# A change to a kernel

A Trainium2 kernel in raw Bass. Each change is traced through the code before it is run; then its result is given, and at the end why.

## The inputs

From the reference program:

~~~python
kernel_name = 'mk_conv_preact_d2_conv_nchw256_r4_b4fd0d'
~~~

The reference program's inputs, by name, type and shape:

~~~text
x: float32 [8, 64, 24, 24]
L0_conv_w_off: float32 [128, 64, 3, 3]
L0_conv_gamma: float32 [64]
L0_conv_beta: float32 [64]
L0_conv_w_pw: float32 [64, 64]
L1_conv_w1: float32 [8, 64]
L1_conv_b1: float32 [8]
L1_conv_w2: float32 [64, 8]
L1_conv_b2: float32 [64]
~~~

## The kernel

This version passes the check below. Parts that the changes do not touch are left out, as marked.

~~~python
import concourse.bass as bass
from concourse import mybir
from contextlib import ExitStack
def deform_conv_then_covariance_attention(nc, x, w_off, gamma, beta, w_pw, w1, b1, w2, b2, out):
    f32 = mybir.dt.float32
    i32 = mybir.dt.int32
    u32 = mybir.dt.uint32
    ALU = mybir.AluOpType
    ACT = mybir.ActivationFunctionType
    AXX = mybir.AxisListType.X
    MAX = bass.bass_isa.ReduceOp.max
    P = 128
    B, C, H, W = x.shape
    HID = w1.shape[0]
    T = B // 2
    PIX = H * W
    HH = H // 2
    Q = HH * W
    GR = W + 4
    GN = GR * GR
    GW = GR * (GR + 1)
    MR, MC = HH + 2, W + 2
    NP = HH // 2
    BANK = 512
    TP = Q // 3
    UNITS = 3 * T
    MAGIC = 1.5 * 2.0 ** 23
    ITERS = 5
    OUT_DVE = (0, 2)
    OUT_ACT = (1, 3)
    EPS = 1e-5
    HALF_BITS = 0x3F000000
    STATS = 6
    EARLY = range(1, 3)
    x_pair = x.rearrange("(t par) c h w -> (par c) t (h w)", par=2)
    out_pair = out.rearrange("(t par) c h w -> (par c) t (h w)", par=2)
    w_off_rows = w_off.rearrange("(c par) i kh kw -> par c (i kh kw)", par=2)
    ctx = ExitStack()
    with ctx:
        def sb(name, shape, dt=f32):
            return ctx.enter_context(nc.sbuf_tensor(name, shape, dt))
        def sem(name):
            return ctx.enter_context(nc.semaphore(name))
        xp_ = sb("x_pairs", [P, T, PIX])
        gmap = sb("gmap", [P, B, GW])
        hmap = sb("hmap", [P, B, MR, GR])
        wn = sb("w_off_natural", [P, C * 9])
        wt = sb("w_off_taps", [P, 6, P])
        wpn = sb("w_pw_natural", [P, P])
        wpt = sb("w_pw_blocks", [P, P])
        w1n = sb("w1_natural", [HID, 2, C])
        w1t = sb("w1_t", [P, HID])
        w2n = sb("w2_natural", [P, HID])
        w2t = sb("w2_t", [HID, P])
        gb = sb("gamma_beta", [P, 2])
        b1s = sb("b1_col", [HID, 1])
        b2s = sb("b2_col", [P, 1])
        ident = sb("ident", [P, P])
        lane = sb("lane", [P, 32])
# ... lines 60 to 91 left out
        zero = sb("zero", [P, 1])
        count = sb("far_count", [P, 1])
        rstd_offset = sb("rstd_times_offset", [P, T])
        most = sb("far_images_and_places_beyond_two", [1, 1])
# ... lines 96 to 117 left out
        slval = sb("slot_value", [P, 1])
        sums = sb("bn_sums", [P, 2, 2])
        mom = sb("bn_moments", [P, 2])
        g2 = sb("bn_channel", [P, 2])
        bnv = sb("bn_scalars", [P, 4])
        xr = sb("relu_out", [P, B, Q])
        x1 = sb("x1", [P, B, Q])
        xmean = sb("minus_x_mean", [P, T])
        xt = sb("x1_t", [TP, UNITS, 2, P])
        rsum = sb("relu_sums", [P, B])
        srn = sb("sum_rows", [B, C])
        sapart = sb("sum_rows_apart", [B, B, C])
        mc = sb("x1_mean", [P, T])
        dev2 = sb("mean_deviation_squared", [P, T])
        dprod = sb("diagonal_products", [P, T, C])
        dsum = sb("second_moments", [P, T])
        q3 = sb("gn2_moment", [P, T])
        v3 = sb("gn2_var", [P, T])
        sd3 = sb("gn2_std", [P, T])
        rhs3 = sb("rstd_diagonals_and_shares", [P, T * C + T])
        vals = sb("rstd_and_mean_offset", [P, 2, T])
        tr = sb("trace", [P, T])
        rtr = sb("one_over_trace", [P, T])
        snorm = sb("sqrt_norm", [P, T])
        S = sb("ns_s", [P, T, C])
        X = sb("ns_u_and_factor", [P, T, 1 + C])
        vv = sb("pooled", [P, 2, T])
        hd = sb("hidden", [HID, 2, T])
        att = sb("attention", [P, T])
        ar = sb("attention_rstd", [P, T])
        s1 = sb("out_scale", [P, T])
        c1 = sb("out_shift", [P, T])
        yo = sb("result", [P, B, Q])
        gmap_d = nc.dram_tensor("gmap_scratch", [B * C, GN], f32).ap()
        off_d = nc.dram_tensor("offset_scratch", [P * B * Q, 2], f32).ap()
        off_dv = off_d.rearrange("(p b q) k -> p b (q k)", p=P, b=B)
        ps = ctx.enter_context(nc.psum_tensor("ps", [P, 8, BANK], f32))
        pstat = ps[:, 4, :]
        NS_BANK = (2, 6, 7, 3)
        Q_DVE, Q_ACT = (0, 2), (1, 3)
        XT_BANK = (0, 1, 2, 3, 5, 6)
        XT_ACT = (1, 3, 5)
        NAT_BANK = (5, 0, 1)
        pcov = ps[:, 7, 0:T * C].rearrange("p (t c) -> p t c", c=C)
        prow = ps[:, 3, 0:T * C].rearrange("p (t c) -> p t c", c=C)
        ptrace = ps[:, 3, T * C:T * C + T]
        places = pstat[:, 224:224 + Q]
        x_in = [sem(f"x_tile_in_{t}") for t in range(T)]
        w_in = sem("w_off_in")
        small_in = sem("small_inputs_in")
        wpn_zero = sem("w_pw_zeroed")
        pool_steps = sem("pool_steps")
        dve_steps = sem("dve_steps")
# ... lines 171 to 252 left out
        rtr_ok = sem("traces_ready")
        nat_ps = sem("x1_in_psum")
        nat_ok = sem("x1_ready")
        sn_ok = sem("sqrt_norm_ready")
        first_s_ok = sem("ns_first_s_ready")
        t_ok = sem("ns_factor_ready")
        q_ps = sem("ns_factor_squared_in_psum")
        q_ok = [sem(f"ns_factor_squared_ready_{k}") for k in range(2)]
# ... lines 261 to 263 left out
        vec_ps = sem("ns_vector_in_psum")
        vec_ok = sem("ns_vector_ready")
        hid_ps = sem("hidden_in_psum")
        hid_ok = sem("hidden_ready")
        att_ps = sem("attention_in_psum")
        rstd_offset_ok = sem("rstd_times_offset_ready")
        out_scale_ok = sem("out_scale_ready")
        att_ok = sem("attention_ready")
        yo_ok = [sem(f"result_ready_{k}") for k in range(2)]
        out_done = sem("result_in_dram")
        class Steps:
            def __init__(self, eng, s, base=0, carrier=None):
                self.eng, self.s, self.base, self.n, self.carrier = eng, s, base, 0, carrier
            def then(self, ins):
                self.n = self.n + 1
                ins.then_inc(self.s, 1)
            def wait(self):
                self.eng.wait_ge(self.s, self.base + self.n)
                if self.carrier is not None:
                    self.eng.sem_inc(self.carrier, 1)
            def link(self, ins):
                self.then(ins)
                self.wait()
        def interior(b, p0, r0, c0):
            return gmap[p0:p0 + C, b, 0:GN].rearrange("p (r k) -> p r k", k=GR)[:, r0:r0 + H, c0:c0 + W]
        def conv_window(image_map, first, pairs):
            win = image_map[:, first:first + 2 * GR * pairs].rearrange("p (m k) -> p m k", k=2 * GR)
            return win[:, :, 0:2 * (GR - 2)].rearrange("p m (a k) -> p m a k", a=2)[:, :, :, 0:W]
        def windows(ap, n, step):
            return bass.AP(ap.tensor, ap.offset, [list(ap.ap[0]), [step, n]] + [list(d) for d in ap.ap[1:]])
        def level(t):
            return ps[:, NS_BANK[t], 0:1 + C]
        def rows(ap):
            return ap.rearrange("p (r k) -> p r k", k=W)
        def rows3(ap):
            return ap.rearrange("p d (r k) -> p d r k", k=W)
# ... lines 300 to 303 left out
        def x_unit(u, first, cols):
            at = 2 * P * (u % 2) + first
            return ps[0:TP, XT_BANK[u // 2], at:at + cols]
        def xt_group(g):
            return xt[:, 2 * g:2 * g + 2].rearrange("p u h c -> p (u h c)"), ps[0:TP, XT_BANK[g], 0:4 * P]
        yot, x1t = (ap[:].rearrange("p (t a) q -> p t (a q)", a=2) for ap in (yo, x1))
        block = ctx.enter_context(nc.Block())
        @block.sync
        def _(sp):
            sp.dma_start(xp_[:, 0, :], x_pair[:, 0, :]).then_inc(x_in[0], 16)
            sp.wait_ge(x_in[0], 16)
            for t in range(1, T):
                sp.dma_start(xp_[:, t, :], x_pair[:, t, :]).then_inc(x_in[t], 16)
            def copy_half_map(b):
                for hh in range(2):
                    first = GR * (1 + HH * hh) + 1
                    sp.dma_start(hmap[C * hh:C * hh + C, b].rearrange("p r k -> p (r k)"),
                                 gmap[0:C, b, first:first + MR * GR]).then_inc(half_map_in[b], 16)
            def save_map(b):
                sp.dma_start(gmap_d[bass.ds(b * C, C), :], gmap[0:C, b, 0:GN]).then_inc(gmap_saved, 16)
            def save_offsets(b):
                sp.wait_ge(off_ok, b + 1)
                sp.dma_start(off_dv[:, b, :], off[:, b].rearrange("p q k -> p (q k)")).then_inc(off_saved, 16)
            sp.wait_ge(gm_ok, 1)
            copy_half_map(0)
            for b in range(1, B):
                sp.wait_ge(gm_ok, b + 1)
                sp.dma_start(gmap[C:P, b, 0:GN - GR], gmap[0:C, b, GR:GN]).then_inc(shifted_in[b], 16)
                copy_half_map(b)
                save_map(b - 1)
                if b > 1:
                    save_offsets(b - 2)
            save_map(B - 1)
            for b in range(B - 2, B):
                save_offsets(b)
            for k in range(T // 2):
                for engine, ts in enumerate((OUT_DVE, OUT_ACT)):
                    sp.wait_ge(yo_ok[engine], k + 1)
                    sp.dma_start(out_pair[:, ts[k], :], yot[:, ts[k], :]).then_inc(out_done, 16)
            sp.wait_ge(gmap_saved, 16 * B)
            sp.wait_ge(off_saved, 16 * B)
            sp.wait_ge(out_done, 16 * T)
        @block.gpsimd
        def _(pool):
            steps = Steps(pool, pool_steps)
            nc.gpsimd.memset(gmap[:, :, 0:2 * GR + 2], 0.0).then_inc(maps_zero, 1)
            nc.gpsimd.memset(gmap[:, :, (H + 1) * GR + 2:GW], 0.0).then_inc(maps_zero, 1)
            nc.gpsimd.memset(windows(gmap[:, :, 3 * GR - 2:3 * GR + 2], H - 1, GR), 0.0).then_inc(maps_zero, 1)
            whole = dict(allow_small_or_imprecise_dtypes=True)
            steps.link(nc.gpsimd.iota(iotaq[:], [[1, B * Q]], base=0, channel_multiplier=0, **whole))
            steps.link(nc.gpsimd.iota(iotag[:], [[1, W]], base=1, channel_multiplier=0, **whole))
            steps.link(nc.gpsimd.iota(f_row0[:], [[0, 1]], base=-1, channel_multiplier=B * Q, **whole))
            steps.link(nc.gpsimd.iota(rowcol0[:, 1:2], [[0, 1]], base=1, channel_multiplier=0, **whole))
            for hh in range(2):
                half = slice(C * hh, C * hh + C)
                steps.link(nc.gpsimd.iota(chan[half], [[0, 1]], base=0, channel_multiplier=1, **whole))
                steps.link(nc.gpsimd.iota(rowcol0[half, 0:1], [[0, 1]], base=1 + HH * hh, channel_multiplier=0,
                                          **whole))
            steps.link(nc.gpsimd.memset(blockones[:], 0.0))
            for par in range(2):
                steps.link(nc.gpsimd.memset(blockones[C * par:C * par + C, C * par:C * par + C], 1.0))
            steps.link(nc.gpsimd.iota(weight64[:], [[C, B]], base=0, channel_multiplier=0, **whole))
            pool.sem_inc(positions_ok, 1)
            pool.wait_ge(wpn_zero, 1)
            for hh in range(2):
                half = slice(C * hh, C * hh + C)
                pool.dma_start(wpn[half, half], w_pw).then_inc(small_in, 16)
                pool.dma_start(w1n[:, hh, :], w1).then_inc(small_in, 16)
                pool.dma_start(w2n[half, :], w2).then_inc(small_in, 16)
                pool.dma_start(gb[half, 0:1], gamma.rearrange("(c k) -> c k", k=1)).then_inc(small_in, 16)
                pool.dma_start(gb[half, 1:2], beta.rearrange("(c k) -> c k", k=1)).then_inc(small_in, 16)
                pool.dma_start(b2s[half, :], b2.rearrange("(c k) -> c k", k=1)).then_inc(small_in, 16)
            pool.dma_start(b1s[:], b1.rearrange("(c k) -> c k", k=1)).then_inc(small_in, 16)
            nc.gpsimd.tensor_scalar(row_bias, rowcol0[:, 0:1], 1.0, -0.5 - 0.5 / W, ALU.mult,
# ... lines 378 to 382 left out
            def gather_map():
                nc.gpsimd.indirect_dma_start(slm[:].rearrange("p r k -> p (r k)"), None, gmap_d,
                                             bass.IndirectOffsetOnAxis(gidx[:, 1:2], 0)).then_inc(slot_map_in, 16)
            def gather_offset():
                nc.gpsimd.indirect_dma_start(slo[:], None, off_d, bass.IndirectOffsetOnAxis(gidx[:, 0:1], 0)
                                             ).then_inc(slot_off_in, 16)
# ... lines 389 to 401 left out
            with nc.gpsimd.If(more > HALF_BITS):
                pool.wait_ge(count_ok, 1)
                nc.gpsimd.partition_all_reduce(rounds_max[:], count[:], P, MAX).then_inc(rounds_max_ok, 1)
                pool.wait_ge(rounds_ok, 1)
                rounds = nc.gpsimd.value_load(mosti[0:1, :])
# ... lines 407 to 412 left out
        def _(act):
            for par in range(2):
                act.dma_start(wn[C * par:C * par + C, :], w_off_rows[par]).then_inc(w_in, 16)
            def gn1_std(g, t0, t1):
                act.wait_ge(gn1_v, g)
                nc.scalar.activation(v1[:, t0:t1], v1[:, t0:t1], ACT.Sqrt, bias=eps[:]).then_inc(gn1_sd, 1)
            def normalised(b):
                t, src = b // 2, slice(C * (b % 2), C * (b % 2) + C)
                full = xp_[src, t, :].rearrange("p (r k) -> p r k", k=W)
                return full, dict(func=ACT.Identity, bias=nb1[src, t:t + 1], scale=r1[src, t:t + 1])
            def fill_gmap(b):
                if b == 0:
                    act.wait_ge(maps_zero, 3)
                full, gn = normalised(b)
                nc.scalar.activation(interior(b, 0, 2, 2), full, **gn).then_inc(gm_ok, 1)
            def left_differences(b, par):
                act.wait_ge(dx_ok, b + 1)
                if b >= 2:
                    act.wait_ge(image_done, b)
                nc.scalar.copy(rows3(hrow[:, par]), windows(dx[:, par, 0:HH, 0:W], 3, MC - 1)).then_inc(left_ok, 1)
                if b >= 2:
                    act.wait_ge(along, 4 * (b - 2) + 4)
                nc.scalar.copy(rows(mrow[:, par]), hmap[:, b, 0:HH, 1:1 + W]).then_inc(above_ok, 1)
            def positive_parts(b, par):
                act.wait_ge(conv_ok, b + 1)
                if b >= 2:
                    act.wait_ge(chosen, 2 * (b - 2) + 2)
                kq = ps[:, 2 * par:2 * par + 2, 0:Q].rearrange("p a (m k) -> p k a m", k=2)
                nc.scalar.activation(pos[:, par].rearrange("p k (a m) -> p k a m", a=2), kq,
                                     ACT.Relu).then_inc(pos_ok, 1)
            def save_offsets(b, par):
                flat = off[:, b].rearrange("p q k -> p (q k)")
                nc.scalar.copy(flat.rearrange("p (k n) -> p k n", k=2),
                               ps[:, 2 * par:2 * par + 2, 0:Q]).then_inc(off_ok, 1)
            def abs_parts(b, par):
                act.wait_ge(off_ok, b + 1)
                if b >= 2:
                    act.wait_ge(across, 2 * (b - 2) + 2)
                nc.scalar.activation(ab[:, par], off[:, b].rearrange("p q k -> p k q"), ACT.Abs).then_inc(abs_ok, 1)
            def far_mask(b):
                act.wait_ge(far_ok, b + 1)
                nc.scalar.activation(mask[:, b], far[:, b], ACT.Relu, bias=neg1[:],
                                     accum_out=excess[:, b:b + 1]).then_inc(mask_ok, 1)
            gn1_std(1, 0, 1)
# ... lines 457 to 488 left out
            nc.scalar.copy(wpt[:], ps[:, 7, 0:P])
            nc.scalar.copy(w1t[:], ps[:, 7, P:P + HID])
            nc.scalar.copy(w2t[:], ps[0:HID, 7, 2 * P:3 * P]).then_inc(wready, 1)
            nc.scalar.activation(xmean[:], mv1[:, :, 0], ACT.Identity, scale=-1.0).then_inc(act_steps, 1)
            act.wait_ge(act_steps, 1)
            def center_x(t):
                nc.scalar.activation(xp_[:, t], xp_[:, t], ACT.Identity, bias=xmean[:, t:t + 1]).then_inc(xc_ok, 1)
            for t in range(2):
                center_x(t)
# ... lines 498 to 502 left out
            slot_steps = Steps(act, place_steps)
            slot_steps.then(nc.scalar.activation(in_half, place, ACT.Identity, bias=row_bias, scale=1.0 / W))
            slot_steps.link(nc.scalar.activation(at_W, place, ACT.Identity, bias=column_bias))
            slot_steps.link(nc.scalar.activation(first_row, in_half, ACT.Identity, bias=magic))
            slot_steps.link(nc.scalar.activation(slrc[:, 0:1], first_row, ACT.Identity, bias=minus_magic))
            nc.scalar.activation(slrc[:, 1:2], slrc[:, 0:1], ACT.Identity, bias=at_W,
                                 scale=-float(W)).then_inc(place_ok, 1)
            act.wait_ge(counts_ps, 1)
            nc.scalar.activation(mostrow[:], ps[0:1, 7, 0:P], ACT.Relu, bias=minus_two[0:1],
                                 accum_out=most[:]).then_inc(most_ok, 1)
            def sum_of_squares(g, b0, b1):
                act.wait_ge(zeroed, g + 1)
                nc.scalar.activation(x1[:, b0:b1], xd[:, b0:b1], ACT.Square,
                                     accum_out=sums[:, g, 1:2]).then_inc(sums_ok, 1)
            sum_of_squares(0, 0, STATS)
# ... lines 518 to 520 left out
            for k in range(2):
                last = nc.scalar.activation(stent[:, k], iotag[:], ACT.Abs, bias=slrc[:, k:k + 1], scale=-1.0)
            last.then_inc(act_steps, 1)
            act.wait_ge(act_steps, 2)
            nc.scalar.activation(stent[:], stent[:], ACT.Relu, bias=1.0, scale=-1.0).then_inc(tents_ok, 1)
            center_x(3)
            sum_of_squares(1, STATS, B)
            act.wait_ge(bn_v, 1)
            nc.scalar.activation(bnv[:, 0:1], bnv[:, 0:1], ACT.Sqrt, bias=eps[:], scale=-1.0).then_inc(bn_sd, 1)
            act.wait_ge(bn_ok, 1)
            for n, (b0, b1) in enumerate(((0, 1), (1, 2), (2, 4), (4, 6), (6, 8))):
                act.wait_ge(slot_put, n + 1)
                nc.scalar.activation(xr[:, b0:b1, :], xd[:, b0:b1, :], ACT.Relu, bias=bnv[:, 3:4],
                                     scale=bnv[:, 1:2]).then_inc(xr_ok, 1)
            for g in XT_ACT:
                act.wait_ge(pw_ok, g + 1)
                nc.scalar.copy(*xt_group(g)).then_inc(xt_act, 1)
            def copy_natural(j):
                act.wait_ge(nat_ps, j + 1)
                nc.scalar.activation(x1[:, j], ps[:, NAT_BANK[j % 3], 0:Q], ACT.Identity,
                                     bias=mv1[:, j // 2, 0:1]).then_inc(nat_ok, 1)
            for j in range(2):
                copy_natural(j)
            act.wait_ge(gn2_vps, 1)
            nc.scalar.activation(sd3[:], pstat[:, 48:48 + T], ACT.Sqrt, bias=eps[:], scale=0.5).then_inc(gn2_sd, 1)
            for j in range(2, 4):
                copy_natural(j)
            act.wait_ge(rtr_ok, 1)
            nc.scalar.activation(snorm[:], tr[:], ACT.Sqrt, scale=1.0 / PIX).then_inc(sn_ok, 1)
            nc.scalar.preload_act_table(ACT.Sigmoid)
            for k in range(ITERS - 1):
                for n, t in enumerate(Q_ACT):
                    act.wait_ge(q_ps, T * k + t + 1)
                    nc.scalar.copy(X[:, t], level(t)).then_inc(q_ok[1], 1)
                if k < ITERS - 2:
                    for t in range(T):
                        act.wait_ge(t_ok, T * (k + 1) + t + 1)
                        if k == 0:
                            act.wait_ge(u_ok, t + 1)
                        nc.scalar.copy(S[:, t], level(t)[:, 1:1 + C]).then_inc(s_ok, 1)
                if k in (1, 2):
                    copy_natural(3 + k)
            for j in range(6, B):
                copy_natural(j)
            act.wait_ge(hid_ps, 1)
            nc.scalar.activation(hd[:], pstat[0:HID, 256:256 + B].rearrange("p (a n) -> p a n", a=2), ACT.Relu,
                                 bias=b1s[:]).then_inc(hid_ok, 1)
            act.wait_ge(att_ps, 1)
            for par in range(2):
                h = slice(C * par, C * par + C)
                last = nc.scalar.activation(att[h], pstat[h, 320 + T * par:320 + T * par + T], ACT.Sigmoid, bias=b2s[h])
            last.then_inc(att_ok, 1)
            act.wait_ge(out_scale_ok, 1)
            for t in OUT_ACT:
                nc.scalar.activation(yot[:, t], x1t[:, t], ACT.Identity, bias=c1[:, t:t + 1],
                                     scale=s1[:, t:t + 1]).then_inc(yo_ok[1], 1)
        @block.tensor
        def _(pe):
            mm = nc.tensor.matmul
            def stay_busy(n, bank):
                for _ in range(n):
                    mm(ps[:, bank, 0:P], ident[:], ident[:], start=True, stop=True)
            def gn1_group(g, t0, t1):
                pe.wait_ge(gn1_mv, g)
                n = 2 * (t1 - t0)
                rhs = mv1[:, t0:t1, :].rearrange("p t k -> p (t k)")
                mm(pstat[:, 2 * t0:2 * t0 + n], pairm[:], rhs, start=True, stop=True).then_inc(gn1_ps, 1)
            pe.wait_ge(ones_ok, 1)
            for n in (2, 2, 2, 2, 1):
                mm(ps[:, 7, 0:n * P], ones[:], windows(ones[:], n, 0), start=True, stop=True)
            pe.wait_ge(consts, 1)
            pe.wait_ge(mats, 1)
            gn1_group(1, 0, 1)
            pe.wait_ge(w_in, 32)
            taps = wn[:].rearrange("p (i k) -> p k i", k=9)
            def tap_to(rows, bank, at, k):
                return mm(ps[rows, bank, P * at:P * at + P], taps[:, k, :], ident[:], start=True, stop=True)
            lower, upper = slice(0, C), slice(C, P)
            for at, (first, second) in enumerate(((0, 3), (1, 4), (2, 5), (6, 6), (7, 7), (8, 8))):
                tap_to(lower, 5 + at // 3, at % 3, first)
                last = tap_to(upper, 5 + at // 3, at % 3, second)
                if at % 3 == 2:
                    last.then_inc(wtrans, 1)
            def conv(b, par, between=None):
# ... lines 605 to 610 left out
                def tile(par_out, chunk, rows, slot, first, start, stop):
                    out = slice(C * par_out, C * par_out + C)
                    at = first + 2 * GR * (NP * chunk + 1 - par_out)
                    return mm(ps[out, 2 * par + chunk, 0:Q], wt[rows, slot, out], conv_window(gmap[rows, b], at, NP),
                              start=start, stop=stop)
                for kx in range(3):
                    for chunk in range(2):
                        for par_out in range(2):
                            tile(par_out, chunk, slice(0, P), kx, kx + 2, start=(kx == 0), stop=False)
                if between is not None:
                    between()
                    pe.wait_ge(singles_ok, 1)
                for kx in range(3):
                    for par_out in range(2):
                        for chunk in range(2):
                            last = tile(par_out, chunk, slice(C * chunk, C * chunk + C), 3 + kx,
                                        (2 - chunk) * GR + kx + 2, start=False, stop=(kx == 2))
                last.then_inc(conv_ok, 1)
# ... lines 629 to 634 left out
            nc.tensor.transpose(ps[:, 7, 0:P], wpn[:], ident[:])
            nc.tensor.transpose(ps[:, 7, P:P + HID], w1n[:].rearrange("p a n -> p (a n)"), ident[0:HID, 0:HID])
            nc.tensor.transpose(ps[0:HID, 7, 2 * P:3 * P], w2n[:], ident[:]).then_inc(wtrans, 1)
            def start_unit(u):
                t, k = divmod(u, 3)
                pe.wait_ge(xc_ok, t + 1)
                for hh in range(2):
                    at = Q * hh + TP * k
                    mm(x_unit(u, P * hh, P), xp_[:, t, at:at + TP], ident[:], start=(u % 2 == 0 and hh == 0), stop=False)
            def finish_group(g):
                units = range(2 * g, 2 * g + 2)
                for u, par in [(u, par) for par in range(2) for u in units] if g == 0 else [
                        (u, par) for u in units for par in range(2)]:
                    t, k = divmod(u, 3)
                    pe.wait_ge(xr_ok, t + 2 if t else par + 1)
                    out = x_unit(u, 0, 2 * P).rearrange("p (h a c) -> p a h c", h=2, a=2)[:, par]
                    last = mm(out, xr[:, 2 * t + par, TP * k:TP * k + TP], wpt[:], start=False,
                              stop=(u % 2 == 1 and par == 1))
                last.then_inc(pw_ok, 1)
            pe.wait_ge(halfs_ok, 1)
            for b in range(B - 1):
                pe.wait_ge(mask_ok, b + 1)
                last = mm(places, ident[:], mask[:, b, :], start=(b == 0), stop=(b == B - 2))
            last.then_inc(places_ps, 1)
            pe.wait_ge(wready, 1)
            pe.wait_ge(counts_ok, 1)
            for k in range(3):
                last = mm(ps[0:1, 7, 0:P], counts[:, k:k + 1], ident[:], start=(k == 0), stop=(k == 2))
            last.then_inc(counts_ps, 1)
            pe.wait_ge(off_ok, B)
            for u in range(6):
                start_unit(u)
            pe.wait_ge(most_ok, 1)
            pe.wait_ge(slot_off_in, 16)
            for u in range(6, UNITS):
                start_unit(u)
            pe.wait_ge(bn_mv, 1)
            mm(pstat[:, 32:34], halfs[:], mom[:], start=True, stop=True).then_inc(bn_ps, 1)
            stay_busy(9, 7)
            def covariance(t):
                group = (3 * t + 2) // 2
                pe.wait_ge(xt_act, sum(g <= group for g in XT_ACT))
                pe.wait_ge(xt_dve, sum(g <= group for g in range(len(XT_BANK)) if g not in XT_ACT))
                for k in range(3):
                    for hh in range(2):
                        for par in range(2):
                            m = xt[:, 3 * t + k, hh, C * par:C * par + C]
                            last = mm(pcov[C * par:C * par + C, t], m, m, start=(t == 0 and k == 0 and hh == 0),
                                      stop=(t == T - 1 and k == 2 and hh == 1))
                return last
            def remove_means(t):
                pe.wait_ge(apart_ok, 1)
                for par in range(2):
                    mm(pcov[C * par:C * par + C, t], sapart[:, 2 * t + par], srn[:], start=False, stop=False)
            def natural(j):
                if j >= 3:
                    pe.wait_ge(nat_ok, j - 2)
                t, hh = divmod(j, 2)
                for k in range(3):
                    last = nc.tensor.transpose(ps[:, NAT_BANK[j % 3], TP * k:TP * k + TP], xt[:, 3 * t + k, hh],
                                               ident[0:TP, 0:TP])
                last.then_inc(nat_ps, 1)
            for g in range(3):
                finish_group(g)
            covariance(0)
            finish_group(3)
            covariance(1)
            finish_group(4)
            pe.wait_ge(wst_ok, 1)
            pe.wait_ge(rs_ok, T)
            mm(pstat[0:B, 64:64 + C], rsum[:], wst[:], start=True, stop=True)
            for par in range(2):
                last = mm(pstat[C * par:C * par + C, 52:52 + T], wst[:], rsum[:, par:B:2], start=True, stop=True)
            last.then_inc(sums_ps, 1)
            finish_group(5)
            covariance(2)
            pe.wait_ge(mc_ok, 1)
            mm(pstat[:, 56:56 + T], pairm[:], mc[:], start=True, stop=True).then_inc(gm_ps, 1)
            for t in range(T):
                remove_means(t)
            covariance(3).then_inc(cov_ps, 1)
            natural(0)
            natural(1)
            stay_busy(2, 2)
            pe.wait_ge(gn2_q, 1)
            mm(pstat[:, 48:48 + T], pairm[:], q3[:], start=True, stop=True).then_inc(gn2_vps, 1)
            natural(2)
            natural(3)
            stay_busy(3, 2)
            pe.wait_ge(rhs3_ok, 1)
            mm(ps[:, 3, 0:T * C + T], blockones[:], rhs3[:], start=True, stop=True).then_inc(row_ps, 1)
            natural(4)
            natural(5)
            stay_busy(3, 2)
            factor, square, with_u = X[:, :, 1:1 + C], X[:, :, 1:1 + C], X[:]
            def products(t, out, left, right):
                for par in range(2):
                    h = slice(C * par, C * par + C)
                    last = mm(out[h], left[h, t], right[h, t], start=True, stop=True)
                return last
            for k in range(ITERS - 1):
                for t in range(T):
                    pe.wait_ge(t_ok, T * k + t + 1)
                    if k == 1:
                        pe.wait_ge(u_ok, t + 1)
                    if k:
                        pe.wait_ge(s_ok, T * (k - 1) + t + 1)
                    products(t, level(t), factor, with_u).then_inc(q_ps, 1)
                for t in range(T):
                    pe.wait_ge(q_ok[t % 2], 2 * k + t // 2 + 1)
                    if k:
                        products(t, level(t)[:, 1:1 + C], S, square).then_inc(s_ps, 1)
                    else:
                        products(t, level(t), S, with_u).then_inc(s_ps, 1)
            natural(6)
            pe.wait_ge(t_ok, T * ITERS)
            for t in range(T):
                for par in range(2):
                    h = slice(C * par, C * par + C)
                    last = mm(pstat[h, 216 + t:217 + t], factor[h, t], X[h, t, 0:1], start=True, stop=True)
            last.then_inc(vec_ps, 1)
            natural(7)
            pe.wait_ge(vec_ok, 1)
            mm(pstat[0:HID, 256:256 + B], w1t[:], vv[:].rearrange("p a n -> p (a n)"), start=True,
               stop=True).then_inc(hid_ps, 1)
            pe.wait_ge(hid_ok, 1)
            mm(pstat[:, 320:320 + B], w2t[:], hd[:].rearrange("p a n -> p (a n)"), start=True,
               stop=True).then_inc(att_ps, 1)
        @block.vector
        def _(dve):
            v = nc.vector
            steps = Steps(dve, dve_steps)
            link, then, wait = steps.link, steps.then, steps.wait
            v.memset(ones[:], 1.0).then_inc(ones_ok, 1)
            for j in range(32):
                last = v.memset(lane[:, j:j + 1], float(j))
            then(last)
            v.memset(eps[:], EPS)
            then(v.memset(ident[:], 0.0))
            wait()
            link(v.transpose(lanet[:], lane[:]))
            for q in range(0, P, 32):
                blk = slice(q, q + 32)
                last = v.tensor_tensor(ident[blk, blk], lane[blk], lanet[blk], ALU.is_equal)
            last.then_inc(consts, 1)
            def later_constants():
                v.memset(wpn[:], 0.0).then_inc(wpn_zero, 1)
                v.memset(vv[:], 0.0)
                v.memset(X[:, :, 0:1], 1.0)
                v.memset(zero[:], 0.0)
                v.memset(neg1[:], -1.0).then_inc(image_done, 1)
            def over(m, k):
                g = m[:].rearrange("p (g k) -> p g k", k=k)
                return [g[:, :, j:j + 1].broadcast_to([P, P // k, k]) for j in range(k)]
            dve.wait_ge(consts, 1)
            v.tensor_tensor(pairm[:].rearrange("p (g k) -> p g k", k=2), *over(ident, 2), ALU.add).then_inc(mats, 1)
            def sum_of_halves():
                idh = ident[:].rearrange("p (h c) -> p h c", h=2)
                h0, h1 = (idh[:, j:j + 1, :].broadcast_to([P, 2, C]) for j in range(2))
                v.tensor_tensor(halfs[:].rearrange("p (h c) -> p h c", h=2), h0, h1, ALU.add).then_inc(halfs_ok, 1)
            def late_constants():
                link(v.tensor_tensor(id64[:], ident[:, 0:C], ident[:, C:P], ALU.add))
                then(v.tensor_scalar(id15[:], id64[:], 1.5, None, ALU.mult))
                dve.wait_ge(wready, 1)
                v.tensor_tensor(wst[:], wpt[:, 0:C], wpt[:, C:P], ALU.add).then_inc(wst_ok, 1)
            def gn1_mean_var(t0, t1):
                for t in range(t0, t1):
                    dve.wait_ge(x_in[t], 16)
                    for k in range(2):
                        then(v.bn_stats(st1[:, t, k, :], xp_[:, t, Q * k:Q * k + Q]))
                wait()
                for t in range(t0, t1):
                    last = v.bn_aggr(mv1[:, t, :], st1[:, t].rearrange("p a n -> p (a n)"))
                last.then_inc(gn1_mv, 1)
            def gn1_scale(g, t0, t1):
                dve.wait_ge(gn1_ps, g)
                view = pstat[:, 0:2 * T].rearrange("p (t k) -> p t k", t=T)[:, t0:t1, :]
                dev = dev1[:, t0:t1]
                link(v.scalar_tensor_tensor(dev, view[:, :, 0], -0.5, mv1[:, t0:t1, 0], ALU.mult, ALU.add))
                link(v.tensor_tensor(dev, dev, dev, ALU.mult))
                v.scalar_tensor_tensor(v1[:, t0:t1], view[:, :, 1], 0.5, dev, ALU.mult, ALU.add).then_inc(gn1_v, 1)
                dve.wait_ge(gn1_sd, g)
                link(v.reciprocal(r1[:, t0:t1], v1[:, t0:t1]))
                v.scalar_tensor_tensor(nb1[:, t0:t1], view[:, :, 0], -0.5, r1[:, t0:t1], ALU.mult,
                                       ALU.mult).then_inc(gn1_ok, 1)
# ... lines 820 to 830 left out
            def differences(b, par):
                dve.wait_ge(half_map_in[b], 32)
                v.tensor_tensor(dx[:, par], hmap[:, b, :, 1:MC], hmap[:, b, :, 0:MC - 1],
                                ALU.subtract).then_inc(dx_ok, 1)
            def image_step(b, par, ahead=True, current=True, before=True, between=None):
                h, g = hrow[:, par], hrow[:, 1 - par]
                if ahead:
# ... lines 838 to 840 left out
                def largest_offset():
                    dve.wait_ge(abs_ok, b + 1)
                    v.tensor_tensor(far[:, b], ab[:, par, 0], ab[:, par, 1], ALU.max).then_inc(far_ok, 1)
# ... lines 844 to 907 left out
            def zero_far(g, b0, b1):
                v.scalar_tensor_tensor(xd[:, b0:b1], mask[:, b0:b1], 0.0, xd[:, b0:b1], ALU.is_equal, ALU.mult,
                                       accum_out=sums[:, g, 0:1]).then_inc(zeroed, 1)
            def locate_slot():
# ... lines 912 to 917 left out
                then(v.scalar_tensor_tensor(top8[:, 0:B - 1], excess[:, 0:B - 1], 0.0, weight64[:, 0:B - 1], ALU.is_gt,
                                            ALU.mult, accum_out=chans))
                link(v.scalar_tensor_tensor(yo[:, 0], places, 0.0, from_one, ALU.is_gt, ALU.mult, accum_out=place))
                then(v.tensor_scalar(in_seven, code, 0.0, float(C * (B - 1)), ALU.is_gt, ALU.mult))
                then(v.tensor_scalar(chans, chans, float(C * (B - 1)), None, ALU.min))
# ... lines 923 to 954 left out
            def find_slot(steps):
                link, then = steps.link, steps.then
                for dst, by, mark in ((row, W, then), (img, Q, link)):
                    mark(v.tensor_scalar(dst, at, 1.0 / by, 0.5 / by - 0.5, ALU.mult, ALU.add))
                for dst, mark in ((row, then), (img, link)):
                    mark(v.tensor_scalar(dst, dst, MAGIC, MAGIC, ALU.add, ALU.subtract))
                v.scalar_tensor_tensor(gidx[:, 0:1], at, 1.0, f_row0[:], ALU.add, ALU.add)
                v.scalar_tensor_tensor(gidx[:, 1:2], img, float(C), chan[:], ALU.mult, ALU.add).then_inc(rows_ok, 1)
                then(v.tensor_scalar(maskf, iotaf, at, None, ALU.is_equal))
                then(v.scalar_tensor_tensor(slr[:, 0:1], img, -float(HH), row, ALU.mult, ALU.add))
                link(v.scalar_tensor_tensor(slr[:, 1:2], row, -float(W), at, ALU.mult, ALU.add))
                link(v.tensor_tensor(slr[:], slr[:], rowcol0[:], ALU.add))
# ... lines 967 to 983 left out
            with v.If(more > HALF_BITS):
# ... lines 985 to 987 left out
                dve.wait_ge(sums_ok, 2)
                yof = yo[:].rearrange("p b q -> p (b q)")
                first.link(v.tensor_scalar(yof, farf, 1.0, None, ALU.is_gt))
                v.reduce_sum(count[:], yof, AXX).then_inc(count_ok, 1)
                dve.wait_ge(rounds_max_ok, 1)
                v.tensor_copy(mosti[:], rounds_max[:]).then_inc(rounds_ok, 1)
                dve.wait_ge(rounds_ok, 1)
                rounds = v.value_load(mosti[0:1, :])
                with v.Fori(0, rounds) as n:
                    PER = 21
# ... lines 998 to 1017 left out
            dve.wait_ge(weights_ok, 1)
            link(v.scalar_tensor_tensor(rows(yo[:, 0:2].rearrange("p b q -> p (b q)")), slm[:, 2:2 + H, 2:2 + W],
                                        counts[:, 0:1], sw[:], ALU.mult, ALU.mult, accum_out=slval[:]))
            v.tensor_tensor(mom[:, 0:1], mom[:, 0:1], slval[:], ALU.add)
            v.scalar_tensor_tensor(mom[:, 1:2], slval[:], slval[:], mom[:, 1:2], ALU.mult, ALU.add).then_inc(bn_mv, 1)
            def put_slot(b0, b1):
                v.copy_predicated(xd[:, b0:b1].rearrange("p b q -> p (b q)"),
                                  mask[:, b0:b1].rearrange("p b q -> p (b q)").bitcast(i32),
                                  slval[:].broadcast_to([P, (b1 - b0) * Q])).then_inc(slot_put, 1)
            put_slot(0, 1)
            dve.wait_ge(bn_ps, 1)
            link(v.tensor_scalar(g2[:], pstat[:, 32:34], -0.5 / (B * Q), None, ALU.mult))
            v.scalar_tensor_tensor(bnv[:, 0:1], g2[:, 0:1], g2[:, 0:1], g2[:, 1:2], ALU.mult,
                                   ALU.add).then_inc(bn_v, 1)
# ... lines 1032 to 1038 left out
            def copy_group(g):
                dve.wait_ge(pw_ok, g + 1)
                v.tensor_copy(*xt_group(g)).then_inc(xt_dve, 1)
            def relu_sums(j):
                dve.wait_ge(xr_ok, j + 2)
                v.reduce_sum(rsum[:, 2 * j:2 * j + 2], xr[:, 2 * j:2 * j + 2], AXX).then_inc(rs_ok, 1)
# ... lines 1045 to 1052 left out
            dve.wait_ge(sums_ps, 1)
            srow = pstat[0:B, 64:64 + C]
            v.tensor_scalar(srn[:], srow, -1.0 / PIX, None, ALU.mult)
            v.tensor_tensor(sapart[:], windows(srow, B, 0), ident[0:B, 0:B].unsqueeze(2).broadcast_to([B, B, C]),
                            ALU.mult).then_inc(apart_ok, 1)
            link(v.scalar_tensor_tensor(mc[:], pstat[:, 52:52 + T], 1.0 / PIX, mv1[:, :, 0], ALU.mult, ALU.add))
            dve.sem_inc(mc_ok, 1)
            dve.wait_ge(gm_ps, 1)
            gm2 = pstat[:, 56:56 + T]
            then(v.scalar_tensor_tensor(vals[:, 1], gm2, -0.5, mv1[:, :, 0], ALU.mult, ALU.add))
            link(v.scalar_tensor_tensor(mc[:], gm2, -0.5, mc[:], ALU.mult, ALU.add))
# ... lines 1064 to 1080 left out
            def first_s(t):
                v.scalar_tensor_tensor(S[:, t], dprod[:, t], rtr[:, t:t + 1], prow[:, t], ALU.mult,
                                       ALU.mult).then_inc(first_s_ok, 1)
            def first_factor(t):
                dve.wait_ge(first_s_ok, t + 1)
                v.scalar_tensor_tensor(X[:, t, 1:1 + C], S[:, t], -0.5, id15[:], ALU.mult, ALU.add).then_inc(t_ok, 1)
            first_s(0)
            for t in range(1, T):
                first_s(t)
                first_factor(t - 1)
            first_factor(T - 1)
            for k in range(ITERS - 1):
                for t in Q_DVE:
                    dve.wait_ge(q_ps, T * k + t + 1)
                    v.tensor_copy(X[:, t], level(t)).then_inc(q_ok[0], 1)
                for t in range(T):
                    dve.wait_ge(s_ps, T * k + t + 1)
                    v.scalar_tensor_tensor(X[:, t, 1:1 + C], level(t)[:, 1:1 + C], -0.5, id15[:], ALU.mult,
                                           ALU.add).then_inc(t_ok, 1)
                    if k == 0:
                        v.tensor_copy(X[:, t, 0:1], level(t)[:, 0:1]).then_inc(u_ok, 1)
            v.tensor_tensor(rstd_offset[:], vals[:, 1], mv1[:, :, 0], ALU.subtract).then_inc(rstd_offset_ok, 1)
            dve.wait_ge(rstd_offset_ok, 1)
            v.tensor_tensor(rstd_offset[:], rstd_offset[:], vals[:, 0], ALU.mult).then_inc(rstd_offset_ok, 1)
            dve.wait_ge(vec_ps, 1)
            dve.wait_ge(sn_ok, 1)
            for par in range(2):
                h = slice(C * par, C * par + C)
                last = v.scalar_tensor_tensor(vv[h, par, :], pstat[h, 216:216 + T], 1.0 / C, snorm[h], ALU.mult,
                                              ALU.mult)
            last.then_inc(vec_ok, 1)
            dve.wait_ge(nat_ok, B)
            dve.wait_ge(att_ok, 1)
            dve.wait_ge(rstd_offset_ok, 2)
            then(v.tensor_tensor(ar[:], att[:], vals[:, 0], ALU.mult))
            then(v.tensor_tensor(c1[:], att[:], rstd_offset[:], ALU.mult))
            wait()
            v.tensor_scalar(s1[:], ar[:], 1.0, None, ALU.add).then_inc(out_scale_ok, 1)
            dve.wait_ge(out_scale_ok, 1)
            for t in OUT_DVE:
                v.tensor_scalar(yot[:, t], x1t[:, t], s1[:, t:t + 1], c1[:, t:t + 1], ALU.mult,
                                ALU.add).then_inc(yo_ok[0], 1)
_INS = ['x', 'L0_conv_w_off', 'L0_conv_gamma', 'L0_conv_beta', 'L0_conv_w_pw',
        'L1_conv_w1', 'L1_conv_b1', 'L1_conv_w2', 'L1_conv_b2']
_OUTS = [((8, 64, 24, 24), 'float32')]
def kernel(**inputs):
    import numpy as _np
    import concourse.bacc as _bacc
    from concourse import mybir as _mybir
    from concourse.bass_utils import run_bass_kernel_spmd as _run
    nc = _bacc.Bacc("TRN2", target_bir_lowering=False, num_devices=1)
    arrays, args = {}, []
    for name in _INS:
        a = _np.ascontiguousarray(inputs[name])
        arrays[f"in_{name}_dram"] = a
        args.append(nc.dram_tensor(f"in_{name}_dram", a.shape, _mybir.dt.from_np(a.dtype), kind="ExternalInput").ap())
    for i, (shape, dtype) in enumerate(_OUTS):
        dt = _mybir.dt.from_np(_np.dtype(dtype))
        args.append(nc.dram_tensor(f"out_{i}_dram", shape, dt, kind="ExternalOutput").ap())
    deform_conv_then_covariance_attention(nc, *args)
    r = _run(nc, [arrays], core_ids=[0])
    return r.results[0]["out_0_dram"]
~~~

## The check

Each version is built for the chip and then run in the instruction-level simulator with its race detector on. The run must end, and the outputs must be finite and agree with the reference within bounds. A version can fail by a data race, a semaphore race, a deadlock, NaN or inf, wrong values, a read of memory that it has not written, or a refusal by the build. The simulator fills memory that was never written with NaN and refuses most reads of bytes that still belong to an earlier tile.

## Change 1, to the kernel above

~~~diff
--- before.py
+++ after.py
@@ -26,8 +26,6 @@
     UNITS = 3 * T
     MAGIC = 1.5 * 2.0 ** 23
     ITERS = 5
-    OUT_DVE = (0, 2)
-    OUT_ACT = (1, 3)
     EPS = 1e-5
     HALF_BITS = 0x3F000000
     STATS = 6
@@ -141,7 +139,7 @@
         snorm = sb("sqrt_norm", [P, T])
         S = sb("ns_s", [P, T, C])
         X = sb("ns_u_and_factor", [P, T, 1 + C])
-        vv = sb("pooled", [P, 2, T])
+        vv = sb("pooled", [P, T])
         hd = sb("hidden", [HID, 2, T])
         att = sb("attention", [P, T])
         ar = sb("attention_rstd", [P, T])
@@ -336,10 +334,11 @@
             save_map(B - 1)
             for b in range(B - 2, B):
                 save_offsets(b)
-            for k in range(T // 2):
-                for engine, ts in enumerate((OUT_DVE, OUT_ACT)):
-                    sp.wait_ge(yo_ok[engine], k + 1)
-                    sp.dma_start(out_pair[:, ts[k], :], yot[:, ts[k], :]).then_inc(out_done, 16)
+            for engine, count, t in ((0, 1, 0), (1, 1, 1), (0, 2, 2), (0, 3, 3)):
+                sp.wait_ge(yo_ok[engine], count)
+                if t == T - 1:
+                    sp.wait_ge(yo_ok[1], 2)
+                sp.dma_start(out_pair[:, t, :], yot[:, t, :]).then_inc(out_done, 16)
             sp.wait_ge(gmap_saved, 16 * B)
             sp.wait_ge(off_saved, 16 * B)
             sp.wait_ge(out_done, 16 * T)
@@ -560,19 +559,17 @@
                         nc.scalar.copy(S[:, t], level(t)[:, 1:1 + C]).then_inc(s_ok, 1)
                 if k in (1, 2):
                     copy_natural(3 + k)
-            for j in range(6, B):
-                copy_natural(j)
+            copy_natural(6)
             act.wait_ge(hid_ps, 1)
             nc.scalar.activation(hd[:], pstat[0:HID, 256:256 + B].rearrange("p (a n) -> p a n", a=2), ACT.Relu,
                                  bias=b1s[:]).then_inc(hid_ok, 1)
+            copy_natural(7)
             act.wait_ge(att_ps, 1)
-            for par in range(2):
-                h = slice(C * par, C * par + C)
-                last = nc.scalar.activation(att[h], pstat[h, 320 + T * par:320 + T * par + T], ACT.Sigmoid, bias=b2s[h])
-            last.then_inc(att_ok, 1)
+            nc.scalar.activation(att[:], pstat[:, 320:320 + T], ACT.Sigmoid, bias=b2s[:]).then_inc(att_ok, 1)
             act.wait_ge(out_scale_ok, 1)
-            for t in OUT_ACT:
-                nc.scalar.activation(yot[:, t], x1t[:, t], ACT.Identity, bias=c1[:, t:t + 1],
+            act.wait_ge(nat_ok, B)
+            for y, x_now, t in ((yot[:, 1], x1t[:, 1], 1), (yo[:, B - 1], x1[:, B - 1], T - 1)):
+                nc.scalar.activation(y, x_now, ACT.Identity, bias=c1[:, t:t + 1],
                                      scale=s1[:, t:t + 1]).then_inc(yo_ok[1], 1)
         @block.tensor
         def _(pe):
@@ -686,14 +683,15 @@
                 pe.wait_ge(apart_ok, 1)
                 for par in range(2):
                     mm(pcov[C * par:C * par + C, t], sapart[:, 2 * t + par], srn[:], start=False, stop=False)
-            def natural(j):
+            def natural(j, pieces=range(3)):
                 if j >= 3:
                     pe.wait_ge(nat_ok, j - 2)
                 t, hh = divmod(j, 2)
-                for k in range(3):
+                for k in pieces:
                     last = nc.tensor.transpose(ps[:, NAT_BANK[j % 3], TP * k:TP * k + TP], xt[:, 3 * t + k, hh],
                                                ident[0:TP, 0:TP])
-                last.then_inc(nat_ps, 1)
+                if k == 2:
+                    last.then_inc(nat_ps, 1)
             for g in range(3):
                 finish_group(g)
             covariance(0)
@@ -746,20 +744,26 @@
                         products(t, level(t)[:, 1:1 + C], S, square).then_inc(s_ps, 1)
                     else:
                         products(t, level(t), S, with_u).then_inc(s_ps, 1)
-            natural(6)
-            pe.wait_ge(t_ok, T * ITERS)
+                if k == 0:
+                    natural(6)
             for t in range(T):
+                pe.wait_ge(t_ok, T * (ITERS - 1) + t + 1)
                 for par in range(2):
                     h = slice(C * par, C * par + C)
                     last = mm(pstat[h, 216 + t:217 + t], factor[h, t], X[h, t, 0:1], start=True, stop=True)
             last.then_inc(vec_ps, 1)
-            natural(7)
+            natural(7, range(2))
             pe.wait_ge(vec_ok, 1)
-            mm(pstat[0:HID, 256:256 + B], w1t[:], vv[:].rearrange("p a n -> p (a n)"), start=True,
-               stop=True).then_inc(hid_ps, 1)
+            for par in range(2):
+                h = slice(C * par, C * par + C)
+                last = mm(pstat[0:HID, 256 + T * par:256 + T * par + T], w1t[h], vv[h], start=True, stop=True)
+            last.then_inc(hid_ps, 1)
+            natural(7, range(2, 3))
             pe.wait_ge(hid_ok, 1)
-            mm(pstat[:, 320:320 + B], w2t[:], hd[:].rearrange("p a n -> p (a n)"), start=True,
-               stop=True).then_inc(att_ps, 1)
+            for par in range(2):
+                h = slice(C * par, C * par + C)
+                last = mm(pstat[h, 320:320 + T], w2t[:, h], hd[:, par], start=True, stop=True)
+            last.then_inc(att_ps, 1)
         @block.vector
         def _(dve):
             v = nc.vector
@@ -779,7 +783,6 @@
             last.then_inc(consts, 1)
             def later_constants():
                 v.memset(wpn[:], 0.0).then_inc(wpn_zero, 1)
-                v.memset(vv[:], 0.0)
                 v.memset(X[:, :, 0:1], 1.0)
                 v.memset(zero[:], 0.0)
                 v.memset(neg1[:], -1.0).then_inc(image_done, 1)
@@ -1104,11 +1107,8 @@
             v.tensor_tensor(rstd_offset[:], rstd_offset[:], vals[:, 0], ALU.mult).then_inc(rstd_offset_ok, 1)
             dve.wait_ge(vec_ps, 1)
             dve.wait_ge(sn_ok, 1)
-            for par in range(2):
-                h = slice(C * par, C * par + C)
-                last = v.scalar_tensor_tensor(vv[h, par, :], pstat[h, 216:216 + T], 1.0 / C, snorm[h], ALU.mult,
-                                              ALU.mult)
-            last.then_inc(vec_ok, 1)
+            v.scalar_tensor_tensor(vv[:], pstat[:, 216:216 + T], 1.0 / C, snorm[:], ALU.mult,
+                                   ALU.mult).then_inc(vec_ok, 1)
             dve.wait_ge(nat_ok, B)
             dve.wait_ge(att_ok, 1)
             dve.wait_ge(rstd_offset_ok, 2)
@@ -1117,9 +1117,8 @@
             wait()
             v.tensor_scalar(s1[:], ar[:], 1.0, None, ALU.add).then_inc(out_scale_ok, 1)
             dve.wait_ge(out_scale_ok, 1)
-            for t in OUT_DVE:
-                v.tensor_scalar(yot[:, t], x1t[:, t], s1[:, t:t + 1], c1[:, t:t + 1], ALU.mult,
-                                ALU.add).then_inc(yo_ok[0], 1)
+            for y, x_now, t in ((yot[:, 0], x1t[:, 0], 0), (yot[:, 2], x1t[:, 2], 2), (yo[:, B - 2], x1[:, B - 2], 3)):
+                v.tensor_scalar(y, x_now, s1[:, t:t + 1], c1[:, t:t + 1], ALU.mult, ALU.add).then_inc(yo_ok[0], 1)
 _INS = ['x', 'L0_conv_w_off', 'L0_conv_gamma', 'L0_conv_beta', 'L0_conv_w_pw',
         'L1_conv_w1', 'L1_conv_b1', 'L1_conv_w2', 'L1_conv_b2']
 _OUTS = [((8, 64, 24, 24), 'float32')]
~~~

### Trace

1. Hunks in diff order.
 - `OUT_DVE`, `OUT_ACT` removed.
 - `vv` shrinks from `[P, 2, T]` to `[P, T]`.
 - SP output loop becomes four entries over `yo_ok[0]`, `yo_ok[1]`, `out_done`.
 - ACT: `copy_natural(6)`, hidden Relu, `copy_natural(7)`, one Sigmoid over `pstat[:, 320:324]`, a new `nat_ok` wait, outputs for t=1 and for `yo[:, 7]`.
 - PE: `natural` takes pieces; `natural(6)` moves into k=0; the vector products wait per t; `natural(7)` is split; the hidden and attention matmuls become two halves each (bank 4).
 - DVE: the `vv` memset goes, one `vv` write replaces two, three output pieces replace two.

2. Shapes: B=8, C=64, T=4, Q=288, TP=96, P=128. Every printed use of the two removed constants is replaced. In SP, `count` is a loop variable local to that function, so `count[:]` in the Pool and Vector closures still means the tensor.

3. SP trips: `yo_ok[0]`>=1 stores t=0; `yo_ok[1]`>=1 stores t=1; `yo_ok[0]`>=2 stores t=2; `yo_ok[0]`>=3 and `yo_ok[1]`>=2 store t=3. DVE increments once each for `yot[:,0]`, `yot[:,2]`, `yo[:,6]`. ACT increments for `yot[:,1]`, then `yo[:,7]`. Since `yot` joins images 2t and 2t+1, t=3 is images 6 and 7, and both writers are waited for. Four DMAs give `out_done` 64, equal to `16 * T`.

4. Does `vv` have every byte written without the memset? `v.scalar_tensor_tensor(vv[:], pstat[:, 216:216 + T], ...)` writes all 128 partitions and four columns. Its PSUM source gets both halves from `mm(pstat[h, 216 + t:217 + t], ...)`. There is one PSUM tensor input, and `snorm` is SBUF, covered by `sn_ok`. The removed memset carried no increment; `wpn_zero` and `image_done` sit on instructions that remain.

5. Vector products: the old wait was `t_ok`>=20; the new ones are 17, 18, 19, 20. `t_ok` has DVE as its one incrementer, four from `first_factor` and then four per k, so 16+t+1 is exactly tile t of k=3. Is the u column `X[h, t, 0:1]` ready? The k=3 copy of `level(t)` into `X[:, t]` is followed by PE's `pe.wait_ge(q_ok[t % 2], 2 * k + t // 2 + 1)`, passed for all t. The later factor write touches only columns 1 to 64. While the t=0 product writes bank 4, DVE reads banks 6, 7 and 3 for t=1..3, and ACT reads bank 5. Different banks do not collide.

6. `natural(6)` at k=0 waits `nat_ok`>=4, meaning copies 0 to 3. ACT issues those before `act.wait_ge(rtr_ok, 1)`, and they need only naturals 0 to 3, issued earlier by PE. No cycle. It writes bank 5, whose previous user j=3 is covered by that count. `nat_ps` still rises in order: j=6 makes 7. `copy_natural(4)` and `(5)` at k=1 and 2 still wait for 5 and 6. NS banks are 2, 6, 7, 3, so bank 5 stays untouched until `copy_natural(6)`.

7. `natural(7, range(2))` waits `nat_ok`>=5, met by `copy_natural(4)`, the last reader of bank 0. It ends with k=1 and gives no increment. `natural(7, range(2, 3))` ends with k=2 and makes `nat_ps` 8. The pieces cover columns 0-95, 96-191 and 192-287; matmuls between them use bank 4. Nothing accumulates here, and the earlier pieces' data survives.

8. Does the new ACT order deadlock? PE: products, `vec_ps`, two pieces, wait `vec_ok`, hidden, last piece, wait `hid_ok`. ACT: copy 6, wait `hid_ps`, Relu gives `hid_ok`, copy 7 waits for the piece PE has already issued ahead of its `hid_ok` wait. Then attention proceeds. DVE needs `nat_ok`>=8 and `att_ok`, both supplied without waiting for DVE's outputs. The chain ends.

9. Hidden values: `w1t` holds w1 transposed in both halves, because `w1n[:, hh, :]` is loaded twice. `w1t[h]`, `vv[h]` contract 64 partitions starting at 0 or 64 and give columns 256+4*par. Without the zero padding, the sums are the same as before. The second `start=True` clears bits, not the first half's data, in disjoint columns. Output is `[HID, 2, T]` in the order the Relu reads.

10. Can those two matmuls collide? They use row tiles 0-63 and 64-127 and write four columns each into bank 4 at the same starting partition. The Trainium skill's PSUM page says different row tiles into one bank × quadrant may collide on the chip, from four fp32 columns. No wait separates them. This is a genuine hardware concern. Both are on TensorE, the columns are disjoint, and matmuls start and complete in program order, by the tensor engine page. Whether the race detector treats this pair as a bank conflict is not shown by any printed line, so it remains an open risk.

11. Attention: `w2t[:, h]`, `hd[:, par]` both contract partitions 0 to HID, the same row start, and write different partition halves at 320:324. PE waited `hid_ok`, so ACT's bank 4 read is over. The single Sigmoid waits `att_ps`, on the last matmul; `b2s[:]` has both halves loaded. `att[:]` is fully written.

12. Final reads: ACT's `x1t[:, 1]` and `x1[:, 7]` are its own writes, and `act.wait_ge(nat_ok, B)` orders them. DVE has its own `nat_ok` wait. `c1` is covered by `wait()` before `s1`, and `s1` by `out_scale_ok`, which both engines wait for. For t=3, both halves use `s1[:, 3:4]` and `c1[:, 3:4]`. DVE and ACT write disjoint images 6 and 7.

13. Weighing: values, counts and the wait chain all close. The riskiest new ordering, the early vector products, is closed by `pe.wait_ge(t_ok, T * (ITERS - 1) + t + 1)` with the earlier `q_ok` waits. The one remaining possibility is the two row tiles sharing bank 4, which would appear as a bank conflict if checked. The forecast is a pass, with that reservation.

Verdict before the run: it passes the check (chance of passing: 80 in 100).

### Result

The version failed with a data race.

~~~text
PsumBankConflict: PSUM bank conflict (core 0): PE WRITE(ps) and the earlier PE WRITE(ps) both use PSUM bank 4, partitions 0-31, and nothing orders them: the earlier instruction is PE instruction #448 and engine PE is only synchronized with PE instructions through #445. PSUM collision: two Tensor Engine matmuls from different row tiles (stationary operands at SBUF partitions 0 and 64, tiling mode 64x32) write the same PSUM bank quadrant (partitions 0-7 and 0-7) without ordering. The PE array runs different row tiles of one tiling mode concurrently; on trn2 this is NRT error 1004 (PSUM_COLLISION) at 4 or more fp32 columns per matmul and silently wrong sums at 1-2 columns.
Prior Instruction I-1077 :  PE Matmult wait:S[ns_vector_ready]>=1 out=[dt.float32@ps_set+2304:[[4096, 8], [1, 4]]] in=[dt.float32@pooled_set:[[4, 64], [1, 4]], dt.float32@w1_t_set:[[8, 64], [1, 8]]] start_tensor_calc=True stop_tensor_calc=True tile_size=(64, 32) tile_position=(0, 0) 
Current Instruction I-1078 :  PE Matmult out=[dt.float32@ps_set+2308:[[4096, 8], [1, 4]]] in=[dt.float32@pooled_set+256:[[4, 64], [1, 4]], dt.float32@w1_t_set+512:[[8, 64], [1, 8]]] start_tensor_calc=True stop_tensor_calc=True tile_size=(64, 32) tile_position=(64, 0)  update:S[hidden_in_psum]++1
~~~

## Trying a fix

Step 10 found it: I-1077 and I-1078 are the two `w1t[h]`, `vv[h]` matmuls, row tiles (0, 0) and (64, 0), both writing bank 4, partitions 0-7. A repair must make the second wait for the first's completion; a wait keeps the compact `vv` and the single Relu.

~~~diff
--- before.py
+++ after.py
@@ -561,5 +561,5 @@
                     copy_natural(3 + k)
             copy_natural(6)
-            act.wait_ge(hid_ps, 1)
+            act.wait_ge(hid_ps, 2)
             nc.scalar.activation(hd[:], pstat[0:HID, 256:256 + B].rearrange("p (a n) -> p a n", a=2), ACT.Relu,
                                  bias=b1s[:]).then_inc(hid_ok, 1)
@@ -757,6 +757,7 @@
             for par in range(2):
                 h = slice(C * par, C * par + C)
-                last = mm(pstat[0:HID, 256 + T * par:256 + T * par + T], w1t[h], vv[h], start=True, stop=True)
-            last.then_inc(hid_ps, 1)
+                if par:
+                    pe.wait_ge(hid_ps, 1)
+                mm(pstat[0:HID, 256 + T * par:256 + T * par + T], w1t[h], vv[h], start=True, stop=True).then_inc(hid_ps, 1)
             natural(7, range(2, 3))
             pe.wait_ge(hid_ok, 1)
~~~

The first matmul increments `hid_ps` on completion, and PE waits for it before the second, so the row tiles no longer overlap. The second increment is ordered after that wait, and ACT now waits for 2, so its Relu sees both halves. PE needs nothing from ACT between them, so no cycle arises. The vector products use separate quadrants per row tile, and both attention matmuls start at row 0. A hidden second fault is the main remaining risk. Chance of passing: 91 in 100.

The patched version passed the check.

The run confirms that the self-wait on `hid_ps` and ACT's count of 2 satisfy the check; the patched version was not run on a chip. This cures the fault, since the first matmul completes before the second starts. It gives up the overlap of the two hidden matmuls and keeps the rest of change 1. "A repair must make the second wait" is too strong: separate banks, or one matmul over 128 partitions, would also remove the conflict.

## Why change 1 failed

The deciding rule is on the Trainium skill's PSUM page: different row tiles may not access one bank × quadrant at the same time, and disjoint columns do not help. Before change 1 the hidden layer was one matmul over all 128 partitions, with a zero-padded `vv`, so there was no second row tile. The fault is real on a chip too: that page measured error 1004 from four fp32 columns up, the width written here.

The trace in hindsight. Step 10 found the exact pair and the rule, then discounted them and kept only an open risk. It leaned on "matmuls start and complete in program order". That does not keep two matmuls apart in time: the Trainium skill's tensor engine page has tiles in different row groups running concurrently, with starts about 4 ns apart. With the rule and the four columns already in hand, the risk should not have been left "open" or ranked below a pass in step 13.

Step 9 called the second `start=True` harmless for values, which is right but beside the point.

Steps 5 and 11 hold. The vector products use two row tiles but write different quadrants, and the attention pair, `w2t[:, h]`, has one row start and different partition halves. Both stay as they were in the patched version.

To carry over. When a full-height matmul is split into pieces contracting different partition ranges, check that no two pieces from different row tiles of one tiling mode write one PSUM bank and quadrant with nothing ordering them; disjoint columns and program order on TensorE do not suffice.
